# A change to a kernel

A Trainium2 kernel in Tile. Each change is traced through the code before it is run; then its result is given, and at the end why.

## The inputs

From the reference program:

~~~python
kernel_name = 'mk_macaron_d1_jaxref_r4_75b678'
_drawn_inputs = setup_inputs
def setup_inputs(seed: int=0):
    np.random.seed(seed)
    _w = jnp.asarray
    def _L0_attn_setup():
        import jax, jax.numpy as jnp
        import numpy as np
        D_MODEL = 256
        D_K = 256
        B = 4
        T = 512
        key = jax.random.key(seed)
        k_x, k_q, k_k, k_v = jax.random.split(key, 4)
        s = 1.0 / np.sqrt(D_MODEL)
        return {'x': jax.random.normal(k_x, (B, T, D_MODEL), dtype=jnp.float32), 'Wq': jax.random.normal(k_q, (D_MODEL, D_K), dtype=jnp.float32) * s, 'Wk': jax.random.normal(k_k, (D_MODEL, D_K), dtype=jnp.float32) * s, 'Wv': jax.random.normal(k_v, (D_MODEL, D_K), dtype=jnp.float32) * s}
    _L0_attn_in = _L0_attn_setup()
    def _L0_ffn_setup():
        import jax, jax.numpy as jnp
        import numpy as np
        BLOCK = 16
        _GRID = jnp.array([0.0, 0.5, 1.0, 1.5, 2.0, 3.0, 4.0, 6.0], dtype=jnp.float32)
        _MID = jnp.array([0.25, 0.75, 1.25, 1.75, 2.5, 3.5, 5.0], dtype=jnp.float32)
        def fp4_quant_dequant(x):
            shape = x.shape
            xb = x.reshape(shape[:-1] + (shape[-1] // BLOCK, BLOCK))
            scale = jnp.max(jnp.abs(xb), axis=-1, keepdims=True) / 6.0
            scale = jnp.maximum(scale, jnp.float32(1e-12))
            xn = xb / scale
            idx = jnp.searchsorted(_MID, jnp.abs(xn))
            q = _GRID[idx] * jnp.sign(xn) * scale
            return q.reshape(shape)
        def fp4_linear(x, w):
            xq = fp4_quant_dequant(x)
            wq = fp4_quant_dequant(w)
            return jnp.einsum('bsk,nk->bsn', xq, wq)
        key = jax.random.key(seed)
        k1, k2, k3, k4 = jax.random.split(key, 4)
        H, I = (256, 704)
        x = jax.random.normal(k1, (4, 1024, H), dtype=jnp.float32)
        w_gate = jax.random.normal(k2, (I, H), dtype=jnp.float32) * 0.02
        w_up = jax.random.normal(k3, (I, H), dtype=jnp.float32) * 0.02
        w_down = jax.random.normal(k4, (H, I), dtype=jnp.float32) * 0.02
        return {'x': x, 'w_gate': w_gate, 'w_up': w_up, 'w_down': w_down}
    _L0_ffn_in = _L0_ffn_setup()
    _d = {'L0_attn_x': _L0_attn_in['x'], 'L0_attn_Wq': _L0_attn_in['Wq'], 'L0_attn_Wk': _L0_attn_in['Wk'], 'L0_attn_Wv': _L0_attn_in['Wv'], 'L0_ffn_w_gate': _L0_ffn_in['w_gate'], 'L0_ffn_w_up': _L0_ffn_in['w_up'], 'L0_ffn_w_down': _L0_ffn_in['w_down']}
    _x0 = _d['L0_attn_x']
    _d['L0_attn_x'] = jax.random.normal(jax.random.fold_in(jax.random.key(seed), 1), (4, 2048, 256), dtype=_x0.dtype)
    del _x0
    return _d
def setup_inputs(seed=0):
    import zlib
    import numpy as np
    out = dict(_drawn_inputs(seed))
    spreads = {}
    factors = {}
    for name, (base, spread) in spreads.items():
        noise = np.random.default_rng([zlib.crc32(name.encode()), seed]).standard_normal(out[name].shape)
        drawn = base * np.exp(spread * noise) if base else spread * noise
        out[name] = jnp.asarray(drawn.astype(out[name].dtype))
    for name, factor in factors.items():
        out[name] = (out[name] * factor).astype(out[name].dtype)
    return out
~~~

## The kernel

This version passes the check below.

~~~python
import math
from contextlib import ExitStack
import concourse.bass as bass
import concourse.tile as tile
from concourse import mybir
from concourse._compat import with_exitstack
F32 = mybir.dt.float32
F16 = mybir.dt.float16
BF16 = mybir.dt.bfloat16
I32 = mybir.dt.int32
U16 = mybir.dt.uint16
AF = mybir.ActivationFunctionType
ALU = mybir.AluOpType
AX = mybir.AxisListType
PSUM = bass.MemoryType.PSUM
P = 128
D = 256
DF = 704
BLK = 16
KI = 2
KO = BLK // KI
XB = D // BLK
HB = DF // BLK
UH = DF // 2
G = 512
TPG = G // P
PPG = G // (2 * P)
NKD = 17
PB = 8
SLACK = 2
DOWN = 2.0**-14
NUDGE = 1.0 + 3.0 * 2.0**-10
ROUND = 1.5 * 2.0**32
UPB = 1.0 + 2.0**-22
FIX = 1.0 - 2.0**-21
C6 = UPB / 6.0
CLAMP = 1e-12 * UPB
EXPO = 0x7F800000
LN2 = 0.6931471805599453
def upper(ap):
    return ap.bitcast(BF16).rearrange("p (n two) -> p n two", two=2)[:, :, 1]
@with_exitstack
def macaron(ctx: ExitStack, tc: tile.TileContext, x, wqT, wkT, wv, wgu, wdn, out):
    nc = tc.nc
    V, S, T, GP, SY = nc.vector, nc.scalar, nc.tensor, nc.gpsimd, nc.sync
    B, N, _ = x.shape
    NG = N // G
    NPR = N // (2 * P)
    const = ctx.enter_context(tc.tile_pool(name="const", bufs=1))
    wguT = const.tile([P, 2, 2, 2 * DF], F16, name="wguT")
    wdT = const.tile([P, 2, NKD, P], F16, name="wdT")
    a16 = const.tile([P, 2, 2, D], F16, name="a16")
    wv16 = const.tile([P, 2, 2, D], F16, name="wv16")
    mask = const.tile([P, P], F32, name="mask")
    mhalf = const.tile([P, 2], F32, name="mhalf")
    GP.memset(mhalf, -0.5)
    GP.memset(mask, 0.0)
    GP.affine_select(
        out=mask, in_=mask, pattern=[[-1, P]], compare_op=ALU.is_ge, fill=-3.0e38,
        base=0, channel_multiplier=1,
    )
    MX_G, MX_U, MX_D, MX_V, MX_A = range(5)
    mx = const.tile([P, 5], F32, name="mx")
    eb = const.tile([P, 5], F32, name="eb")
    cw = const.tile([P, 5], F32, name="cw")
    cgu = const.tile([P, 2], F32, name="cgu")
    icu = const.tile([P, 1], F32, name="icu")
    kd = const.tile([P, 1], F32, name="kd")
    ksc = const.tile([P, 2], F32, name="ksc")
    kv = const.tile([P, 1], F32, name="kv")
    def quads(lo, hi):
        while lo < hi:
            c, p0 = divmod(lo, P)
            p1 = min(p0 + {0: 128, 32: 32, 64: 64, 96: 32}[p0], p0 + hi - lo)
            yield c, p0, p1
            lo += p1 - p0
    xp = ctx.enter_context(tc.tile_pool(name="xp", bufs=2))
    fx = ctx.enter_context(tc.tile_pool(name="fx", bufs=2))
    fh = ctx.enter_context(tc.tile_pool(name="fh", bufs=2))
    sm = ctx.enter_context(tc.tile_pool(name="sm", bufs=4))
    ps_gu = ctx.enter_context(tc.tile_pool(name="ps_gu", bufs=1, space=PSUM))
    ps_sc = ctx.enter_context(tc.tile_pool(name="ps_sc", bufs=2, space=PSUM))
    ps_o = ctx.enter_context(tc.tile_pool(name="ps_o", bufs=2, space=PSUM))
    kvp = ctx.enter_context(tc.tile_pool(name="kvp", bufs=5))
    ap_ = ctx.enter_context(tc.tile_pool(name="ap", bufs=2))
    gparts = [slice(0, 3), slice(3, 6), slice(6, 9), slice(9, 11)]
    gus = [ap_.tile([P, r.stop - r.start, D], F32, name="gu", tag="pT", bufs=4) for r in gparts]
    gwork = ap_.tile([P, N], F32, name="gwork", tag="sc")
    dwork = ap_.tile([P, N], F32, name="dwork", tag="sc")
    qk = kvp.tile([P, 2, 2, D], F32, name="qk", tag="xT")
    va = kvp.tile([P, 2, 2, D], F32, name="va", tag="vv")
    def carve(t, *shapes):
        at = 0
        for sh in shapes:
            n = math.prod(sh)
            v = t[:, at : at + n]
            yield v.rearrange("p (a b) -> p a b", a=sh[0]) if len(sh) == 2 else v
            at += n
    gf, gsx, gtw = carve(gwork, (11, D // 2), (11, XB), (11, XB * KI))
    dn, dsx, dinv, dtw, ginv = carve(dwork, (2, DF), (2, HB), (2, HB), (2, HB * KI), (11, XB))
    ident = const.tile([P, P], F32, name="ident")
    GP.memset(ident, 1.0)
    for sign in (1, -1):
        GP.affine_select(
            out=ident, in_=ident, pattern=[[-sign, P]], compare_op=ALU.is_ge, fill=0.0,
            base=0, channel_multiplier=sign,
        )
    own = const.tile([P, 2, 11], F32, name="own")
    GP.memset(own, 0.0)
    for k in range(2):
        for c, p0, p1 in quads(k * DF, (k + 1) * DF):
            GP.memset(own[p0:p1, k, c : c + 1], 1.0)
    def load_gu():
        for r, t in zip(gparts, gus):
            SY.dma_start(t, wgu.rearrange("(c p) d -> p c d", p=P)[:, r, :])
    def load_rest():
        SY.dma_start(dn, wdn.rearrange("(c p) d -> p c d", p=P))
        for t, w in ((qk[:, 0], wqT), (qk[:, 1], wkT), (va[:, 0], wv)):
            SY.dma_start(t, w.rearrange("(c p) d -> p c d", p=P))
    def norms(k, floor):
        n = k.stop - k.start
        across = ps_o.tile([P, 512], F32, name="po")
        T.transpose(across[:n, :P], mx[:, k], ident)
        top = sm.tile([P, 1], F32, name="mr")[:n]
        tops = const.tile([P, P], F32, name="tops")[:n]
        V.tensor_reduce(top, across[:n, :P], AX.X, ALU.max)
        V.tensor_scalar(tops, top.to_broadcast([n, P]), floor, None, ALU.max)
        back = ps_o.tile([P, 512], F32, name="po")
        T.transpose(back[:, :n], tops, ident[:n, :n])
        V.tensor_scalar(eb[:, k].bitcast(I32), back[:, :n].bitcast(I32), EXPO, None, ALU.bitwise_and)
        V.tensor_scalar(cw[:, k].bitcast(I32), eb[:, k].bitcast(I32), EXPO, None, ALU.bitwise_xor)
    def block_max(bm, w, nb):
        V.tensor_reduce(
            bm, w.rearrange("p r (o b i) -> p r b o i", b=nb, i=KI), AX.XY, ALU.max, apply_absolute_value=True
        )
    def times(dst, src, tw):
        n = tw.shape[1]
        ob = lambda ap: ap.rearrange("p r (o e) -> p r o e", o=KO)
        V.tensor_tensor(ob(dst), ob(src), tw[:, :, None, :].to_broadcast([P, n, KO, tw.shape[2]]), ALU.mult)
    def cut(w, f, inv, tw):
        flat = lambda ap: ap.rearrange("p r n -> p (r n)")
        _, n, nb = inv.shape
        S.copy(tw.rearrange("p r (b i) -> p r b i", i=KI), inv[:, :, :, None].to_broadcast([P, n, nb, KI]))
        times(w, w, tw)
        S.activation(flat(f), upper(flat(w)), AF.Copy, scale=DOWN * NUDGE)
        fr = flat(f).bitcast(U16)
        V.tensor_scalar(fr, fr, ROUND, ROUND, ALU.add, ALU.subtract)
    def factors(sx, rsc, tw):
        _, n, nb = sx.shape
        V.tensor_tensor(sx, sx, rsc, ALU.mult)
        V.tensor_scalar(
            tw.rearrange("p r (b i) -> p r b i", i=KI),
            sx[:, :, :, None].to_broadcast([P, n, nb, KI]), 2.0**24, None, ALU.mult,
        )
    def prepare_gu():
        rmx = sm.tile([P, 2, 11], F32, name="rmx", bufs=1)
        for r, t in zip(gparts, gus):
            block_max(gsx[:, r], t, XB)
        V.tensor_reduce(rmx[:, 1, :], gsx, AX.X, ALU.max)
        V.tensor_tensor(rmx[:, 0, :], rmx[:, 1, :], own[:, 0, :], ALU.mult)
        V.tensor_tensor(rmx[:, 1, :], rmx[:, 1, :], own[:, 1, :], ALU.mult)
        V.tensor_reduce(mx[:, 0:2], rmx, AX.X, ALU.max)
        norms(slice(MX_G, MX_U + 1), 6.0 * CLAMP)
        V.tensor_scalar(cgu, eb[:, 0:2], 2.0**-20 * FIX, None, ALU.mult)
        V.reciprocal(icu, cgu[:, 1:2])
        V.tensor_scalar(icu, icu, CLAMP, None, ALU.mult)
        rsc = sm.tile([P, 11], F32, name="rsc", bufs=1)
        V.tensor_scalar(rsc, own[:, 1, :], cw[:, 1:2], None, ALU.mult)
        V.scalar_tensor_tensor(rsc, own[:, 0, :], cw[:, 0:1], rsc, ALU.mult, ALU.add)
        V.tensor_scalar(gsx, gsx, C6, CLAMP, ALU.mult, ALU.max)
        gf16 = gf.bitcast(F16)
        for r, t in zip(gparts, gus):
            V.reciprocal(ginv[:, r], gsx[:, r])
            cut(t, gf16[:, r], ginv[:, r], gtw[:, r])
        factors(gsx, rsc[:, :, None].to_broadcast([P, 11, XB]), gtw)
        for i, (r, t) in enumerate(zip(gparts, gus)):
            times(t, gf16[:, r], gtw[:, r])
            n = r.stop - r.start
            wt = ps_gu.tile([P, 2, 512], F32, name="pg" if i % 2 else "pu")
            for c in range(n):
                for m in range(2):
                    T.transpose(wt[:, m, c * P : (c + 1) * P], t[:, c, m * P : (m + 1) * P], ident)
            hi, lo = (wguT[:, a, :, r.start * P : r.stop * P] for a in range(2))
            S.copy(hi, wt[:, :, : n * P])
            ins = V.tensor_tensor(lo, wt[:, :, : n * P], hi, ALU.subtract)
        return ins
    def prepare_dn():
        block_max(dsx, dn, HB)
        V.tensor_reduce(mx[:, MX_D : MX_D + 1], dsx, AX.XY, ALU.max)
        norms(slice(MX_D, MX_D + 1), 6.0 * CLAMP)
        V.tensor_tensor(kd, cgu[:, 1:2], eb[:, MX_D : MX_D + 1], ALU.mult)
        V.tensor_scalar(kd, kd, 2.0**-21 * FIX, None, ALU.mult)
        V.tensor_scalar(dsx, dsx, C6, CLAMP, ALU.mult, ALU.max)
        rows = [slice(0, 1), slice(1, 2)]
        fs = [ap_.tile([P, 1, DF], F16, name="df", tag="y16", bufs=3) for _ in rows]
        for r, f in zip(rows, fs):
            V.reciprocal(dinv[:, r], dsx[:, r])
            cut(dn[:, r], f, dinv[:, r], dtw[:, r])
        factors(dsx, cw[:, MX_D : MX_D + 1, None].to_broadcast([P, 2, HB]), dtw)
        for m, (r, f) in enumerate(zip(rows, fs)):
            w = ap_.tile([P, 1, DF + P // 2], F32, name="dw", tag="pp")
            times(w[:, :, :DF], f, dtw[:, r])
            w = w[:, 0, :]
            S.copy(w[:, DF:], w[:, : P // 2])
            starts = [i * P for i in range(6)] + [P // 2 + i * P for i in range(5)]
            for c0 in range(0, 11, 4):
                c1 = min(c0 + 4, 11)
                wt = ps_sc.tile([P, 512], F32, name="ps")
                for c in range(c0, c1):
                    T.transpose(wt[:, (c - c0) * P : (c - c0 + 1) * P], w[:, starts[c] : starts[c] + P], ident)
                hi = wdT[:, m, c0:c1, :].rearrange("p c t -> p (c t)")
                S.copy(hi, wt[:, : (c1 - c0) * P])
                if c0 < 6:
                    k = min(c1, 6) - c0
                    lo = wdT[:, m, 11 + c0 : 11 + c0 + k, :].rearrange("p c t -> p (c t)")
                    V.tensor_tensor(lo, wt[:, : k * P], hi[:, : k * P], ALU.subtract)
    def prepare_attn():
        qt, kt, vt, at = qk[:, 0], qk[:, 1], va[:, 0], va[:, 1]
        for m in range(2):
            pa = ps_o.tile([P, 512], F32, name="po")
            for c in range(2):
                T.matmul(pa[:, :D], qt[:, c, m * P : (m + 1) * P], kt[:, c, :], start=c == 0, stop=c == 1)
            S.copy(at[:, m, :], pa[:, :D])
        V.tensor_reduce(mx[:, MX_V : MX_V + 1], vt, AX.XY, ALU.max, apply_absolute_value=True)
        V.tensor_reduce(mx[:, MX_A : MX_A + 1], at, AX.XY, ALU.max, apply_absolute_value=True)
        norms(slice(MX_V, MX_A + 1), 1e-30)
        V.tensor_scalar(ksc[:, 0:1], eb[:, MX_A : MX_A + 1], 2.0**-21, None, ALU.mult)
        V.tensor_scalar(ksc[:, 1:2], eb[:, MX_A : MX_A + 1], -(2.0**-21), None, ALU.mult)
        V.tensor_scalar(kv, eb[:, MX_V : MX_V + 1], 2.0**-6, None, ALU.mult)
        c13 = sm.tile([P, 2], F32, name="c13", bufs=1)
        V.tensor_scalar(c13, cw[:, MX_V : MX_A + 1], 2.0**12, None, ALU.mult)
        for w16, w, k in ((wv16, vt, 0), (a16, at, 1)):
            S.activation(w16[:, 0, :, :], w, AF.Copy, scale=c13[:, k : k + 1])
            V.scalar_tensor_tensor(w16[:, 1, :, :], w, c13[:, k : k + 1], w16[:, 0, :, :], ALU.mult, ALU.subtract)
    def layernorm(xt, sums, pre, split=True):
        n = xt.shape[1]
        nm, sq, ve, rs, r2 = (sm.tile([P, 2], F32, name=pre + s)[:, :n] for s in ("nm", "sq", "ve", "rs", "r2"))
        xn = fx.tile([P, 2 * D], F32, name="xn", bufs=5)[:, : n * D]
        if split:
            xn = xn.rearrange("p (o j e) -> p o j e", o=KO, j=n)
            row = lambda j: (xn[:, :, j, :], xt[:, j, :].rearrange("p (o e) -> p o e", o=KO))
        else:
            xn = xn.rearrange("p (j d) -> p j d", j=n)
            row = lambda j: (xn[:, j, :], xt[:, j, :])
        if sums is None:
            sums = sm.tile([P, 2], F32, name=pre + "s")[:, :n]
            for j in range(n):
                out, src = row(j)
                S.activation(out, src, AF.Copy, accum_out=sums[:, j : j + 1])
        S.activation(nm, sums, AF.Copy, scale=-1.0 / D)
        for j in range(n):
            out, src = row(j)
            S.activation(out, src, AF.Square, bias=nm[:, j : j + 1], accum_out=sq[:, j : j + 1])
        GP.tensor_scalar(ve, sq, 1.0 / D, 1e-5, ALU.mult, ALU.add)
        GP.tensor_tensor(rs, ve, mhalf[:, :n], ALU.pow)
        GP.tensor_tensor(r2, rs, rs, ALU.mult)
        GP.tensor_tensor(r2, r2, ve, ALU.mult)
        GP.tensor_scalar(r2, r2, -0.5, 1.5, ALU.mult, ALU.add)
        GP.tensor_tensor(rs, rs, r2, ALU.mult)
        GP.tensor_tensor(nm, nm, rs, ALU.mult)
        for j in range(n):
            S.activation(*row(j), AF.Identity, bias=nm[:, j : j + 1], scale=rs[:, j : j + 1])
        return xn
    def blocks(v):
        return v.rearrange("p o j (b i) -> p (j b) o i", i=KI)
    def twice(v):
        _, n, nb = v.shape
        return v.rearrange("p j b -> p (j b)")[:, :, None].to_broadcast([P, n * nb, KI])
    def round_e2m1(v, inv, f):
        _, _, n, e = v.shape
        nb = e // KI
        V.tensor_tensor(
            v.rearrange("p o j (b i) -> p o (j b) i", i=KI),
            v.rearrange("p o j (b i) -> p o (j b) i", i=KI),
            inv.rearrange("p j b -> p (j b)")[:, None, :, None].to_broadcast([P, KO, n * nb, KI]),
            ALU.mult,
        )
        S.activation(f, upper(v.rearrange("p o j e -> p (o j e)")), AF.Copy, scale=DOWN * NUDGE)
        V.tensor_scalar(f.bitcast(U16), f.bitcast(U16), ROUND, ROUND, ALU.add, ALU.subtract)
    def halves(v, f, sh, sl):
        _, _, n, e = v.shape
        q = v.rearrange("p o j e -> p (o j e)").bitcast(F16).rearrange("p (j a o e) -> p j a o e", j=n, a=2, o=KO)
        for a, sc in ((0, sh), (1, sl)):
            V.tensor_tensor(
                q[:, :, a].rearrange("p j o e -> p o j e"),
                f.rearrange("p (o j e) -> p o j e", o=KO, j=n),
                sc.rearrange("p (j e) -> p j e", j=n)[:, None, :, :].to_broadcast([P, KO, n, e]),
                ALU.mult,
            )
        return q
    def ffn_x(xn):
        n = xn.shape[2]
        sx = sm.tile([P, 2, XB], F32, name="xs")[:, :n]
        inv = sm.tile([P, 2, XB], F32, name="xinv")[:, :n]
        sh = sm.tile([P, 2 * XB * KI], BF16, name="xsh")[:, : n * XB * KI]
        sl = sm.tile([P, 2 * XB * KI], F16, name="xsl")[:, : n * XB * KI]
        V.tensor_reduce(
            sx.rearrange("p j b -> p (j b)"), blocks(xn), AX.XY, ALU.max, apply_absolute_value=True
        )
        V.tensor_scalar(sx, sx, C6, CLAMP, ALU.mult, ALU.max)
        V.reciprocal(inv, sx)
        pairs = lambda ap: ap.rearrange("p (b i) -> p b i", i=KI)
        S.activation(pairs(sh), twice(sx), AF.Copy, scale=2.0**23)
        V.scalar_tensor_tensor(pairs(sl), twice(sx), 2.0**23, pairs(sh), ALU.mult, ALU.subtract)
        f = fx.tile([P, 2 * D], F16, name="xf")[:, : n * D]
        round_e2m1(xn, inv, f)
        q = halves(xn, f, sh, sl)
        qT = fx.tile([P, 8, P], F16, name="xqT")[:, : 4 * n]
        SY.dma_start_transpose(qT, q.rearrange("p j h o e -> p (j h o e)"))
        return qT
    def ffn_gu(qT):
        n = qT.shape[1] // 4
        h = fh.tile([P, 2 * DF], F32, name="h", bufs=4)[:, : n * DF].rearrange("p (o j e) -> p o j e", o=KO, j=n)
        for j in range(n):
            hj = h[:, :, j, :].rearrange("p (u o) e -> p u o e", u=2)
            by_u = lambda ap: ap[:, :, :UH].rearrange("p u (o e) -> p u o e", o=KO // 2)
            for k in range(2):
                pu = ps_gu.tile([P, 2, 512], F32, name="pu" if k else "pg")
                for u in range(2):
                    c0 = k * DF + u * UH
                    for m, (a, b) in enumerate(((0, 0), (0, 1), (1, 0))):
                        for c in range(2):
                            T.matmul(
                                pu[:, u, :UH], qT[:, 4 * j + 2 * a + c, :], wguT[:, b, c, c0 : c0 + UH],
                                start=m == 0 and c == 0, stop=m == 2 and c == 1,
                            )
                if k == 0:
                    silu(S.activation(hj, by_u(pu), AF.Silu, scale=cgu[:, 0:1]))
                else:
                    V.tensor_tensor(hj, hj, by_u(pu), ALU.mult)
        return h
    def ffn_h(h):
        n = h.shape[2]
        sx = sm.tile([P, 2, HB], F32, name="hs")[:, :n]
        inv = sm.tile([P, 2, HB], F32, name="hinv")[:, :n]
        sh = sm.tile([P, 2 * HB * KI], BF16, name="hsh")[:, : n * HB * KI]
        sl = sm.tile([P, 2 * HB * KI], F16, name="hsl")[:, : n * HB * KI]
        mt, et, pt = (sm.tile([P, 1], F32, name=s) for s in ("hmt", "het", "hpt"))
        V.tensor_reduce(
            sx.rearrange("p j b -> p (j b)"), blocks(h), AX.XY, ALU.max, apply_absolute_value=True
        )
        V.tensor_scalar(sx, sx, C6, icu, ALU.mult, ALU.max, accum_out=mt)
        V.reciprocal(inv, sx)
        f = fh.tile([P, 2 * DF], F16, name="hf", bufs=1)[:, : n * DF]
        round_e2m1(h, inv, f)
        V.tensor_scalar(et.bitcast(I32), mt.bitcast(I32), EXPO, None, ALU.bitwise_and)
        V.tensor_scalar(pt.bitcast(I32), et.bitcast(I32), EXPO, None, ALU.bitwise_xor)
        S.activation(pt, pt, AF.Copy, scale=2.0**22)
        pairs = lambda ap: ap.rearrange("p (b i) -> p b i", i=KI)
        S.activation(pairs(sh), twice(sx), AF.Copy, scale=pt)
        V.scalar_tensor_tensor(pairs(sl), twice(sx), pt, pairs(sh), ALU.mult, ALU.subtract)
        S.activation(et, et, AF.Copy, scale=kd)
        q = halves(h, f, sh, sl)
        hT = fh.tile([P, 2, 11, P], F16, name="hT", bufs=3)[:, :n]
        for j in range(n):
            SY.dma_start_transpose(hT[:, j, :, :], q[:, j].rearrange("p h o e -> p (h o e)"))
        return hT, et
    chunks = [(i, i) for i in range(5)] + [(i, 11 + i) for i in range(5)]
    chunks += [(5, 5), (5, 16)] + [(6 + i, 6 + i) for i in range(5)]
    def ffn_down(hT, et, xt, sums):
        for j in range(xt.shape[1]):
            po = ps_o.tile([P, 512], F32, name="po")
            for n, (a, b) in enumerate(chunks):
                T.matmul(
                    po[:, :D].rearrange("p (m o) -> p m o", m=2), hT[:, j, a, :], wdT[:, :, b, :],
                    start=n == 0, stop=n == NKD - 1,
                )
            V.scalar_tensor_tensor(
                xt[:, j, :], po[:, :D], et, xt[:, j, :], ALU.mult, ALU.add, accum_out=sums[:, j : j + 1]
            )
    def attn_x(xn, h0, xT):
        xs = fx.tile([P, 2, 2, D], F16, name="xs", bufs=1)
        S.activation(xs[:, :, 0, :], xn, AF.Copy, scale=2.0**11)
        V.scalar_tensor_tensor(xs[:, :, 1, :], xn, 2.0**11, xs[:, :, 0, :], ALU.mult, ALU.subtract)
        for j in range(2):
            t = h0 + j
            SY.dma_start_transpose(
                xT[:, :, :, t * P : (t + 1) * P].rearrange("p a b t -> p (a b) t"),
                xs[:, j].rearrange("p a d -> p (a d)"),
            )
    def attn_vy(h0, xT, vv, y16):
        pv = ps_o.tile([P, 2, D], F32, name="po")
        for j in range(2):
            for n, (xh, wh) in enumerate(((0, 0), (0, 1), (1, 0))):
                for c in range(2):
                    T.matmul(
                        pv[:, j, :], xT[:, xh, c, (h0 + j) * P : (h0 + j + 1) * P], wv16[:, wh, c, :],
                        start=n == 0 and c == 0, stop=n == 2 and c == 1,
                    )
        vh, vl = (vv[:, h0 : h0 + 2, a, :D] for a in range(2))
        S.activation(vh, pv, AF.Copy, scale=2.0**-18)
        V.scalar_tensor_tensor(vl, pv, 2.0**-18, vh, ALU.mult, ALU.subtract)
        cols = slice(h0 * P, (h0 + 2) * P)
        py = ps_o.tile([P, 2, D], F32, name="po")
        for m in range(2):
            for n, (ah, xh) in enumerate(((0, 0), (0, 1), (1, 0))):
                for c in range(2):
                    T.matmul(
                        py[:, m, :], a16[:, ah, c, m * P : (m + 1) * P], xT[:, xh, c, cols],
                        start=n == 0 and c == 0, stop=n == 2 and c == 1,
                    )
        S.activation(y16[:, 0], py, AF.Copy, scale=2.0**-18)
        V.scalar_tensor_tensor(y16[:, 1], py, 2.0**-18, y16[:, 0], ALU.mult, ALU.subtract)
    def attn_scores(q, j, xts, y16):
        L = (q + 1) * P
        sc = ap_.tile([P, N], F32, name="sc")
        mc = sm.tile([P, NG + 1], F32, name="mc")
        k = 0
        for s0 in range(0, L, G):
            w = min(G, L - s0)
            ps = ps_sc.tile([P, 512], F32, name="ps")
            for n, (yh, xh) in enumerate(((0, 0), (0, 1), (1, 0))):
                for dc in range(2):
                    T.matmul(
                        ps[:, :w], y16[:, yh, dc, j * P : (j + 1) * P], xts[s0 // G][:, xh, dc, :w],
                        start=n == 0 and dc == 0, stop=n == 2 and dc == 1,
                    )
            f = w if s0 + w < L else w - P
            if f:
                V.tensor_scalar(
                    sc[:, s0 : s0 + f], ps[:, :f], 1.0, None, ALU.mult, ALU.max, accum_out=mc[:, k : k + 1]
                )
                k += 1
            if f < w:
                V.tensor_tensor_reduce(
                    sc[:, L - P : L], ps[:, f:w], mask, 1.0, -3.0e38, ALU.add, ALU.max, accum_out=mc[:, k : k + 1]
                )
                k += 1
        nb = sm.tile([P, 1], F32, name="nb")
        mr = mc[:, 0:1]
        if k > 1:
            mr = sm.tile([P, 1], F32, name="mr")
            V.tensor_reduce(mr, mc[:, :k], AX.X, ALU.max)
        V.tensor_scalar(nb, mr, ksc[:, 1:2], 15.0 * LN2, ALU.mult, ALU.add)
        return sc, nb
    def attn_exp(q, sc, nb):
        L = (q + 1) * P
        softexp(S.activation(sc[:, :L], sc[:, :L], AF.Exp, bias=nb, scale=ksc[:, 0:1]))
        pTs = []
        for s0 in range(0, L // P, PB):
            n = min(PB, L // P - s0)
            pp = ap_.tile([P, 2, PB * P], F16, name="pp", bufs=2)
            pT = ap_.tile([P, 2, PB, P], F16, name="pT", bufs=4)
            es = sc[:, s0 * P : (s0 + n) * P]
            S.copy(pp[:, 0, : n * P], es)
            V.tensor_tensor(pp[:, 1, : n * P], es, pp[:, 0, : n * P], ALU.subtract)
            if n == PB:
                SY.dma_start_transpose(pT.rearrange("p a s q -> p (a s) q"), pp.rearrange("p a s -> p (a s)"))
            else:
                for hl in range(2):
                    SY.dma_start_transpose(pT[:, hl, :n, :], pp[:, hl, : n * P])
            pTs.append(pT)
        return pTs
    def attn_pv(q, pTs, vvs, xt, sums):
        nblk = q + 1
        po = ps_o.tile([P, 512], F32, name="po")
        for s in range(nblk):
            v = vvs[s // TPG]
            pT = pTs[s // PB]
            sb = s % TPG
            i = s % PB
            T.matmul(po[:, : D + 1], pT[:, 0, i, :], v[:, sb, 0, : D + 1], start=s == 0, stop=False)
            T.matmul(po[:, :D], pT[:, 0, i, :], v[:, sb, 1, :D], start=False, stop=False)
            T.matmul(po[:, : D + 1], pT[:, 1, i, :], v[:, sb, 0, : D + 1], start=False, stop=s == nblk - 1)
        rc = sm.tile([P, 1], F32, name="rc")
        V.reciprocal(rc, po[:, D : D + 1])
        V.tensor_tensor(rc, rc, kv, ALU.mult)
        V.scalar_tensor_tensor(xt, po[:, :D], rc, xt, ALU.mult, ALU.add, accum_out=sums)
    last = {"silu": None, "exp": [None] * SLACK}
    def nosync(ins, before):
        if before is not None:
            tc.add_manual_dep(
                ins.ins, before.ins.name,
                mybir.DependencyInfo(mybir.DependencyClass.NoSync, mybir.DependencyReason.DATA),
                reason="activation tables",
            )
    def silu(ins):
        nosync(ins, last["exp"][-SLACK])
        last["silu"] = ins
    def softexp(ins):
        nosync(ins, last["silu"])
        last["exp"].append(ins)
    prs = [(b, p) for b in range(B) for p in range(NPR)]
    nn = len(prs)
    xt, s1, s2, y16s, ln1, lna, ln2, qT1, qT2, h1, h2, hT1, hT2, scs, pTs, xts, vvs = ({} for _ in range(17))
    def rows(ap, n):
        b, p = prs[n]
        return ap[b, p * 2 * P : (p + 1) * 2 * P, :].rearrange("(j p) d -> p j d", p=P)
    def load(n):
        xt[n] = xp.tile([P, 2, D], F32, name="xt", bufs=12)
        SY.dma_start(xt[n], rows(x, n))
    def ln_first(n):
        ln1[n] = layernorm(xt[n], None, "f")
    def down1(n):
        s1[n] = sm.tile([P, 2], F32, name="s1")
        ffn_down(*hT1.pop(n), xt[n], s1[n])
    def lnattn(n):
        k = n // PPG
        if n == 0:
            prepare_attn()
        if n % PPG == 0:
            xts[k] = kvp.tile([P, 2, 2, G], F16, name="xT")
            vvs[k] = kvp.tile([P, TPG, 2, D + 2], F16, name="vv")
            GP.memset(vvs[k][:, :, 0, D : D + 1], 1.0)
        lna[n] = layernorm(xt[n], s1[n], "a", split=False)
    def xattn(n):
        attn_x(lna.pop(n), (n % PPG) * 2, xts[n // PPG])
    def vy(n):
        k = n // PPG
        y16s[n] = ap_.tile([P, 2, 2, 2 * P], F16, name="y16", bufs=3)
        attn_vy((n % PPG) * 2, xts[k], vvs[k], y16s[n])
    def ks(n):
        b, p = prs[n]
        return [b * NG + i for i in range(p // PPG + 1)]
    def scores(n, j):
        q = 2 * prs[n][1] + j
        scs[n, j] = attn_scores(q, j, [xts[k] for k in ks(n)], y16s[n])
    def exps(n, j):
        pTs[n, j] = attn_exp(2 * prs[n][1] + j, *scs.pop((n, j)))
    def pv(n, j):
        if j == 0:
            s2[n] = sm.tile([P, 2], F32, name="s2")
        attn_pv(2 * prs[n][1] + j, pTs.pop((n, j)), [vvs[k] for k in ks(n)], xt[n][:, j, :], s2[n][:, j : j + 1])
    def down2(n):
        s3 = sm.tile([P, 2], F32, name="s3")
        ffn_down(*hT2.pop(n), xt[n], s3)
        SY.dma_start(rows(out, n), xt[n])
    def x1(n):
        qT1[n] = ffn_x(ln1.pop(n))
    def x2(n):
        qT2[n] = ffn_x(ln2.pop(n))
    def gu1(n):
        h1[n] = ffn_gu(qT1.pop(n))
    def gu2(n):
        h2[n] = ffn_gu(qT2.pop(n))
    def hh1(n):
        if n == 0:
            prepare_dn()
        hT1[n] = ffn_h(h1.pop(n))
    def hh2(n):
        hT2[n] = ffn_h(h2.pop(n))
    def lnlast(n):
        ln2[n] = layernorm(xt[n], s2[n], "g")
    done = {(f, 0) for f in (load, ln_first, x1)} | {(load, 1)} | {(f, nn - 1) for f in (lnlast, x2, gu2, hh2, down2)}
    def at(n, f, *a):
        if 0 <= n < nn and (f, n) not in done:
            f(n, *a)
    def step(n):
        at(n, scores, 0)
        at(n - 2, x2)
        at(n, exps, 0)
        at(n - 1, pv, 1)
        at(n - 1, lnlast)
        at(n, scores, 1)
        at(n + 4, gu1)
        at(n + 6, load)
        at(n + 3, down1)
        at(n + 3, lnattn)
        at(n - 2, gu2)
        at(n + 6, ln_first)
        at(n + 2, xattn)
        at(n + 4, hh1)
        at(n, exps, 1)
        at(n - 3, down2)
        at(n + 5, x1)
        at(n + 2, vy)
        at(n, pv, 0)
        at(n - 2, hh2)
    load(0)
    load_gu()
    load(1)
    load_rest()
    ln_first(0)
    x1(0)
    with tc.issue_after(prepare_gu().ins):
        for n in range(-6, -3):
            step(n)
    for n in range(-3, nn):
        step(n)
    z = nn - 1
    one = lambda ap, j: ap[:, j : j + 1]
    lnz, qz, hz, tz = [], [], [], []
    for j in range(2):
        if (z, j) in scs:
            exps(z, j)
        if (z, j) in pTs:
            pv(z, j)
        lnz.append(layernorm(one(xt[z], j), one(s2[z], j), "g"))
    if z - 1 in ln2:
        x2(z - 1)
    qz.append(ffn_x(lnz[0]))
    if z - 2 in hT2:
        down2(z - 2)
    if z - 1 in qT2:
        gu2(z - 1)
    hz.append(ffn_gu(qz[0]))
    qz.append(ffn_x(lnz[1]))
    hz.append(ffn_gu(qz[1]))
    if z - 1 in h2:
        hh2(z - 1)
    tz.append(ffn_h(hz[0]))
    down2(z - 1)
    tz.append(ffn_h(hz[1]))
    for j in range(2):
        s3 = sm.tile([P, 2], F32, name="s3")
        ffn_down(*tz[j], one(xt[z], j), s3)
        SY.dma_start(one(rows(out, z), j), one(xt[z], j))
def _blocked(a, axis):
    import numpy as np
    a = np.moveaxis(np.asarray(a), axis, -1)
    s = a.shape
    a = a.reshape(s[:-1] + (s[-1] // BLK, KO, KI)).swapaxes(-2, -3).reshape(s)
    return np.ascontiguousarray(np.moveaxis(a, -1, axis))
def _unblocked(a):
    import numpy as np
    s = a.shape
    return np.ascontiguousarray(a.reshape(s[:-1] + (KO, s[-1] // BLK, KI)).swapaxes(-2, -3).reshape(s))
def layout(L0_attn_x, L0_attn_Wq, L0_attn_Wk, L0_attn_Wv, L0_ffn_w_gate, L0_ffn_w_up, L0_ffn_w_down):
    import numpy as np
    wg = _blocked(_blocked(L0_ffn_w_gate, 0), 1)
    wu = _blocked(_blocked(L0_ffn_w_up, 0), 1)
    return {
        "x": _blocked(L0_attn_x, 2),
        "wqT": np.ascontiguousarray(_blocked(L0_attn_Wq, 0).T),
        "wkT": np.ascontiguousarray(_blocked(L0_attn_Wk, 0).T),
        "wv": _blocked(_blocked(L0_attn_Wv, 0), 1),
        "wgu": np.concatenate([wg, wu]),
        "wdn": _blocked(_blocked(L0_ffn_w_down, 0), 1),
    }
def kernel(**inputs):
    import concourse.bacc as bacc
    from concourse.bass_utils import run_bass_kernel_spmd
    arrays = layout(**inputs)
    nc = bacc.Bacc("TRN2", target_bir_lowering=False, num_devices=1)
    aps = {k: nc.dram_tensor(k, a.shape, F32, kind="ExternalInput").ap() for k, a in arrays.items()}
    out = nc.dram_tensor("out", arrays["x"].shape, F32, kind="ExternalOutput").ap()
    with tile.TileContext(nc, schedule_with_timeline_sim=True) as tc:
        macaron(tc, out=out, **aps)
    r = run_bass_kernel_spmd(nc, [arrays], core_ids=[0])
    return _unblocked(r.results[0]["out"])
~~~

## The check

Each version is built for the chip and then run in the instruction-level simulator with its race detector on. The run must end, and the outputs must be finite and agree with the reference within bounds. A version can fail by a data race, a semaphore race, a deadlock, NaN or inf, wrong values, a read of memory that it has not written, or a refusal by the build. The simulator fills memory that was never written with NaN and refuses most reads of bytes that still belong to an earlier tile. Tile gives a tile its slot at its first write; tiles of one tag take their slots in the order in which the code first writes them, while other ready work may be reordered; a deadlock over slots is found when the kernel is built. The race detector takes semaphore waits and drains, with what follows from them, as order. Queue order serves between TensorE's matmuls and transposes, except in the row-tile case below; on another engine it does not order a compute instruction's write after an earlier compute instruction's read, whatever the distance. It also counts as data races, when nothing orders them, two engines on one PSUM bank and 32-partition quadrant, reads included; two matmuls from different row tiles of one tiling mode into one bank and quadrant; and two Pool instructions in which different Q7 cores both read or both write the same 16 partitions, the cores being counted from each operand's start partition. A wait on an engine's compute instruction covers its earlier compute instructions. Most reads of SBUF or PSUM bytes last written under another tensor's name are refused, padding included.

## Change 1, to the kernel above

~~~diff
--- before.py
+++ after.py
@@ -1,5 +1,7 @@
 import math
+import re
 from contextlib import ExitStack
+import numpy as np
 import concourse.bass as bass
 import concourse.tile as tile
 from concourse import mybir
@@ -37,16 +39,217 @@
 CLAMP = 1e-12 * UPB
 EXPO = 0x7F800000
 LN2 = 0.6931471805599453
+BYTES = {F32: 4, I32: 4, F16: 2, BF16: 2, U16: 2}
+SWITCH = 200
+class View:
+    def __init__(self, tile, at, parts, dtype, way):
+        self.tile, self.at, self.parts, self.dtype, self.way = tile, at, parts, dtype, way
+    @property
+    def shape(self):
+        return (self.parts, *self.at.shape[1:])
+    def _to(self, at, *step, parts=None, dtype=None):
+        return View(self.tile, at, parts or self.parts, dtype or self.dtype, (*self.way, step))
+    def __getitem__(self, key):
+        key = key if isinstance(key, tuple) else (key,)
+        parts = len(range(*key[0].indices(self.parts)))
+        return self._to(self.at[(slice(None), *key[1:])], "__getitem__", (key,), {}, parts=parts)
+    def rearrange(self, pattern, **sizes):
+        sides = [
+            [g.strip("()").split() for g in re.findall(r"\([^)]*\)|\w+", side)] for side in pattern.split("->")
+        ]
+        known = dict(sizes)
+        for names, n in zip(sides[0], self.at.shape):
+            free = [x for x in names if x not in known]
+            if free:
+                known[free[0]] = n // math.prod(known[x] for x in names if x in known)
+        flat = [[x for names in side for x in names] for side in sides]
+        at = self.at.reshape([known[x] for x in flat[0]]).transpose([flat[0].index(x) for x in flat[1]])
+        at = at.reshape([math.prod(known[x] for x in names) for names in sides[1]])
+        return self._to(at, "rearrange", (pattern,), sizes)
+    def bitcast(self, dtype):
+        at, k = self.at, BYTES[self.dtype] // BYTES[dtype]
+        if k > 1:
+            at = (at[..., None] + np.arange(k)).reshape(*at.shape[:-1], -1)
+        return self._to(at, "bitcast", (dtype,), {}, dtype=dtype)
+    def to_broadcast(self, shape):
+        return self._to(np.broadcast_to(self.at, (1, *shape[1:])), "to_broadcast", (shape,), {})
+    @property
+    def cover(self):
+        if not hasattr(self, "_cover"):
+            bits = np.zeros(self.tile.words, np.uint8)
+            for k in range(BYTES[self.dtype] // 2):
+                bits[self.at.ravel() + k] = 1
+            self._cover = int.from_bytes(np.packbits(bits).tobytes(), "big")
+        return self._cover
+    def real(self):
+        v = self.tile.real()
+        for name, args, kwargs in self.way:
+            v = getattr(v, name)(*args, **kwargs)
+        return v
+class Tile:
+    def __init__(self, pool, shape, dtype, name, tag, bufs):
+        self.pool, self.args, self.made = pool, (shape, dtype, name, tag, bufs), None
+        self.words = math.prod(shape[1:]) * BYTES[dtype] // 2
+        self.writes, self.reads, self.slot, self.first = [], [], (), None
+    def real(self):
+        if self.made is None:
+            shape, dtype, name, tag, bufs = self.args
+            self.made = self.pool.pool.tile(shape, dtype, name=name, tag=tag or name, bufs=bufs)
+        return self.made
+class Pool:
+    def __init__(self, pool, bufs, psum=False):
+        self.pool, self.bufs, self.psum, self.rings = pool, bufs, psum, {}
+    def tile(self, shape, dtype, name, tag=None, bufs=None):
+        t = Tile(self, shape, dtype, name, tag, bufs)
+        t.ring, t.n = self.rings.setdefault(tag or name, []), bufs or self.bufs
+        step = BYTES[dtype] // 2
+        at = (np.arange(math.prod(shape[1:])) * step).reshape(1, *shape[1:])
+        return View(t, at, shape[0], dtype, ())
+class Op:
+    pass
+class Record:
+    def __init__(self):
+        self.ops, self.shift = [], 0
+    def engine(self, name, real):
+        return _Engine(self, name, real)
+    def add(self, engine, real, method, args, kwargs):
+        op = Op()
+        op.engine, op.call, op.method, op.args, op.kwargs = engine, getattr(real, method), method, args, kwargs
+        outs = [kwargs[k] for k in ("out", "accum_out") if isinstance(kwargs.get(k), View)]
+        ins = [v for k, v in kwargs.items() if k not in ("out", "accum_out") and isinstance(v, View)]
+        rest = [v for v in args if isinstance(v, View)]
+        if "out" not in kwargs and isinstance(args[0], View):
+            outs, rest = [rest[0], *outs], rest[1:]
+        op.outs, op.ins = outs, ins + rest
+        op.index, op.deps, op.after = len(self.ops), {}, []
+        op.rank = op.index - self.shift
+        self._depend(op)
+        op.busy, op.late = self._cost(op)
+        op.table = next((f for f in (AF.Silu, AF.Exp) if f in args), None)
+        self.ops.append(op)
+        return op
+    def _depend(self, op):
+        def on(uses, cover, sums=False):
+            for u, c in uses:
+                if c & cover:
+                    op.deps[u] = op.deps.get(u, False) or not (sums and u.engine == "PE")
+        sums = op.method == "matmul" and not op.kwargs["start"]
+        for v in op.ins:
+            on(v.tile.writes, v.cover)
+        for v in op.outs:
+            t, c = v.tile, v.cover
+            if t.first is None:
+                if len(t.ring) >= t.n:
+                    old = t.ring[-t.n]
+                    t.slot = [u for u, _ in old.writes + old.reads]
+                t.last = t.ring[-1].first if t.ring else None
+                t.ring.append(t)
+                t.first = op
+            for u in t.slot:
+                op.deps[u] = True
+            u = t.last if t.first is op else t.first
+            if u not in (None, op):
+                op.deps.setdefault(u, False)
+            on(t.writes, c, sums)
+            on(t.reads, c)
+        for v in op.outs:
+            t, c = v.tile, v.cover
+            t.writes = [x for x in t.writes if x[1] & ~c] + [(op, c)]
+            t.reads = [x for x in t.reads if x[1] & ~c]
+        for v in op.ins:
+            v.tile.reads.append((op, v.cover))
+    def _cost(self, op):
+        size = lambda v: v.at.size
+        views = op.outs + op.ins
+        n = max(map(size, views[:1] + (op.ins[:1] if op.method == "tensor_reduce" else [])))
+        psum = any(v.tile.pool.psum for v in views)
+        accum = isinstance(op.kwargs.get("accum_out"), View)
+        if op.engine == "PE":
+            t = (max(n, 64) / 2.4 + 2.2) * (4 if op.ins[0].dtype == F32 else 1)
+            return t, t + 65
+        if op.engine == "SP":
+            if op.method == "dma_start_transpose":
+                return 1240, 2250 + max(0, n - 500) * 1.2
+            return 490, 2900
+        if op.engine == "POOL":
+            t = 110 if op.method == "memset" else 850 if ALU.pow in op.args else 350
+            return t, t
+        if op.engine == "ACT":
+            t = 95 + n * (0.75 if psum else 0.833) + 90 * accum
+            t += 90 * any(isinstance(op.kwargs.get(k), View) for k in ("scale", "bias"))
+            return t, t + 105
+        fast = not psum and all(BYTES[v.dtype] == 2 for v in views)
+        if op.method == "reciprocal":
+            t = 60 + 6.25 * n
+        else:
+            t = 65 + n * (1.042 if not fast else 0.26 if op.method == "tensor_scalar" else 0.52) + 65 * accum
+        return t, t + 95
+    def order(self):
+        for op in self.ops:
+            for u in op.after:
+                op.deps.setdefault(u, False)
+            op.users, op.left, op.ready = [], len(op.deps), 0.0
+        for op in self.ops:
+            for u in op.deps:
+                u.users.append(op)
+        free = dict.fromkeys(("PE", "ACT", "DVE", "POOL", "SP"), 0.0)
+        waiting = {e: [] for e in free}
+        for op in self.ops:
+            if not op.left:
+                waiting[op.engine].append(op)
+        table, out = None, []
+        while len(out) < len(self.ops):
+            best = None
+            for e, ops in waiting.items():
+                if ops:
+                    t = max(free[e], min(op.ready for op in ops))
+                    if best is None or t < best[0]:
+                        best = (t, e)
+            t, e = best
+            now = [op for op in waiting[e] if op.ready <= t]
+            if e == "ACT":
+                op = min(now, key=lambda o: o.rank + SWITCH * (o.table is not None and o.table != table))
+                if op.table is not None and op.table != table:
+                    table, t = op.table, t + 1290
+            else:
+                op = min(now, key=lambda o: o.rank)
+            waiting[e].remove(op)
+            out.append(op)
+            op.start, free[e] = t, t + op.busy
+            for u in op.users:
+                u.ready = max(u.ready, t + op.late + 24 if u.deps[op] else t + op.busy)
+                u.left -= 1
+                if not u.left:
+                    waiting[u.engine].append(u)
+        return out
+    def emit(self, ops):
+        for op in ops:
+            real = lambda v: v.real() if isinstance(v, View) else v
+            op.call(*map(real, op.args), **{k: real(v) for k, v in op.kwargs.items()})
+class _Engine:
+    def __init__(self, record, name, real):
+        self._of = (record, name, real)
+    def __getattr__(self, method):
+        record, name, real = self._of
+        return lambda *args, **kwargs: record.add(name, real, method, args, kwargs)
 def upper(ap):
     return ap.bitcast(BF16).rearrange("p (n two) -> p n two", two=2)[:, :, 1]
 @with_exitstack
 def macaron(ctx: ExitStack, tc: tile.TileContext, x, wqT, wkT, wv, wgu, wdn, out):
     nc = tc.nc
-    V, S, T, GP, SY = nc.vector, nc.scalar, nc.tensor, nc.gpsimd, nc.sync
+    rec = Record()
+    V, S, T, GP, SY = (
+        rec.engine(name, real)
+        for name, real in (
+            ("DVE", nc.vector), ("ACT", nc.scalar), ("PE", nc.tensor), ("POOL", nc.gpsimd), ("SP", nc.sync)
+        )
+    )
+    def pool(name, bufs, **kw):
+        return Pool(ctx.enter_context(tc.tile_pool(name=name, bufs=bufs, **kw)), bufs, "space" in kw)
     B, N, _ = x.shape
     NG = N // G
     NPR = N // (2 * P)
-    const = ctx.enter_context(tc.tile_pool(name="const", bufs=1))
+    const = pool("const", 1)
     wguT = const.tile([P, 2, 2, 2 * DF], F16, name="wguT")
     wdT = const.tile([P, 2, NKD, P], F16, name="wdT")
     a16 = const.tile([P, 2, 2, D], F16, name="a16")
@@ -74,15 +277,15 @@
             p1 = min(p0 + {0: 128, 32: 32, 64: 64, 96: 32}[p0], p0 + hi - lo)
             yield c, p0, p1
             lo += p1 - p0
-    xp = ctx.enter_context(tc.tile_pool(name="xp", bufs=2))
-    fx = ctx.enter_context(tc.tile_pool(name="fx", bufs=2))
-    fh = ctx.enter_context(tc.tile_pool(name="fh", bufs=2))
-    sm = ctx.enter_context(tc.tile_pool(name="sm", bufs=4))
-    ps_gu = ctx.enter_context(tc.tile_pool(name="ps_gu", bufs=1, space=PSUM))
-    ps_sc = ctx.enter_context(tc.tile_pool(name="ps_sc", bufs=2, space=PSUM))
-    ps_o = ctx.enter_context(tc.tile_pool(name="ps_o", bufs=2, space=PSUM))
-    kvp = ctx.enter_context(tc.tile_pool(name="kvp", bufs=5))
-    ap_ = ctx.enter_context(tc.tile_pool(name="ap", bufs=2))
+    xp = pool("xp", 2)
+    fx = pool("fx", 2)
+    fh = pool("fh", 2)
+    sm = pool("sm", 4)
+    ps_gu = pool("ps_gu", 1, space=PSUM)
+    ps_sc = pool("ps_sc", 2, space=PSUM)
+    ps_o = pool("ps_o", 2, space=PSUM)
+    kvp = pool("kvp", 5)
+    ap_ = pool("ap", 2)
     gparts = [slice(0, 3), slice(3, 6), slice(6, 9), slice(9, 11)]
     gus = [ap_.tile([P, r.stop - r.start, D], F32, name="gu", tag="pT", bufs=4) for r in gparts]
     gwork = ap_.tile([P, N], F32, name="gwork", tag="sc")
@@ -182,8 +385,7 @@
                     T.transpose(wt[:, m, c * P : (c + 1) * P], t[:, c, m * P : (m + 1) * P], ident)
             hi, lo = (wguT[:, a, :, r.start * P : r.stop * P] for a in range(2))
             S.copy(hi, wt[:, :, : n * P])
-            ins = V.tensor_tensor(lo, wt[:, :, : n * P], hi, ALU.subtract)
-        return ins
+            V.tensor_tensor(lo, wt[:, :, : n * P], hi, ALU.subtract)
     def prepare_dn():
         block_max(dsx, dn, HB)
         V.tensor_reduce(mx[:, MX_D : MX_D + 1], dsx, AX.XY, ALU.max)
@@ -378,27 +580,33 @@
                 xT[:, :, :, t * P : (t + 1) * P].rearrange("p a b t -> p (a b) t"),
                 xs[:, j].rearrange("p a d -> p (a d)"),
             )
+    def behind(first, op):
+        if first:
+            op.after.append(first)
+        return op
     def attn_vy(h0, xT, vv, y16):
         pv = ps_o.tile([P, 2, D], F32, name="po")
+        mm = None
         for j in range(2):
             for n, (xh, wh) in enumerate(((0, 0), (0, 1), (1, 0))):
                 for c in range(2):
-                    T.matmul(
+                    mm = behind(mm, T.matmul(
                         pv[:, j, :], xT[:, xh, c, (h0 + j) * P : (h0 + j + 1) * P], wv16[:, wh, c, :],
                         start=n == 0 and c == 0, stop=n == 2 and c == 1,
-                    )
+                    ))
         vh, vl = (vv[:, h0 : h0 + 2, a, :D] for a in range(2))
         S.activation(vh, pv, AF.Copy, scale=2.0**-18)
         V.scalar_tensor_tensor(vl, pv, 2.0**-18, vh, ALU.mult, ALU.subtract)
         cols = slice(h0 * P, (h0 + 2) * P)
         py = ps_o.tile([P, 2, D], F32, name="po")
+        mm = None
         for m in range(2):
             for n, (ah, xh) in enumerate(((0, 0), (0, 1), (1, 0))):
                 for c in range(2):
-                    T.matmul(
+                    mm = behind(mm, T.matmul(
                         py[:, m, :], a16[:, ah, c, m * P : (m + 1) * P], xT[:, xh, c, cols],
                         start=n == 0 and c == 0, stop=n == 2 and c == 1,
-                    )
+                    ))
         S.activation(y16[:, 0], py, AF.Copy, scale=2.0**-18)
         V.scalar_tensor_tensor(y16[:, 1], py, 2.0**-18, y16[:, 0], ALU.mult, ALU.subtract)
     def attn_scores(q, j, xts, y16):
@@ -467,19 +675,12 @@
         V.tensor_tensor(rc, rc, kv, ALU.mult)
         V.scalar_tensor_tensor(xt, po[:, :D], rc, xt, ALU.mult, ALU.add, accum_out=sums)
     last = {"silu": None, "exp": [None] * SLACK}
-    def nosync(ins, before):
-        if before is not None:
-            tc.add_manual_dep(
-                ins.ins, before.ins.name,
-                mybir.DependencyInfo(mybir.DependencyClass.NoSync, mybir.DependencyReason.DATA),
-                reason="activation tables",
-            )
-    def silu(ins):
-        nosync(ins, last["exp"][-SLACK])
-        last["silu"] = ins
-    def softexp(ins):
-        nosync(ins, last["silu"])
-        last["exp"].append(ins)
+    def silu(op):
+        op.after = [u for u in (last["exp"][-SLACK],) if u]
+        last["silu"] = op
+    def softexp(op):
+        op.after = [u for u in (last["silu"],) if u]
+        last["exp"].append(op)
     prs = [(b, p) for b in range(B) for p in range(NPR)]
     nn = len(prs)
     xt, s1, s2, y16s, ln1, lna, ln2, qT1, qT2, h1, h2, hT1, hT2, scs, pTs, xts, vvs = ({} for _ in range(17))
@@ -541,7 +742,7 @@
         hT2[n] = ffn_h(h2.pop(n))
     def lnlast(n):
         ln2[n] = layernorm(xt[n], s2[n], "g")
-    done = {(f, 0) for f in (load, ln_first, x1)} | {(load, 1)} | {(f, nn - 1) for f in (lnlast, x2, gu2, hh2, down2)}
+    done = {(ln_first, 3), (load, 3),(ln_first,4),(load,4)} | {(f, 0) for f in (load, ln_first, x1)} | {(load, 1)} | {(f, nn - 1) for f in (lnlast, x2, gu2, hh2, down2)}
     def at(n, f, *a):
         if 0 <= n < nn and (f, n) not in done:
             f(n, *a)
@@ -572,9 +773,13 @@
     load_rest()
     ln_first(0)
     x1(0)
-    with tc.issue_after(prepare_gu().ins):
-        for n in range(-6, -3):
-            step(n)
+    prepare_gu()
+    for n in range(-6, -3):
+        step(n)
+    load(3)
+    load(4)
+    ln_first(3)
+    ln_first(4)
     for n in range(-3, nn):
         step(n)
     z = nn - 1
@@ -605,18 +810,17 @@
         s3 = sm.tile([P, 2], F32, name="s3")
         ffn_down(*tz[j], one(xt[z], j), s3)
         SY.dma_start(one(rows(out, z), j), one(xt[z], j))
+    with tc.manual_schedule():
+        rec.emit(rec.order())
 def _blocked(a, axis):
-    import numpy as np
     a = np.moveaxis(np.asarray(a), axis, -1)
     s = a.shape
     a = a.reshape(s[:-1] + (s[-1] // BLK, KO, KI)).swapaxes(-2, -3).reshape(s)
     return np.ascontiguousarray(np.moveaxis(a, -1, axis))
 def _unblocked(a):
-    import numpy as np
     s = a.shape
     return np.ascontiguousarray(a.reshape(s[:-1] + (KO, s[-1] // BLK, KI)).swapaxes(-2, -3).reshape(s))
 def layout(L0_attn_x, L0_attn_Wq, L0_attn_Wk, L0_attn_Wv, L0_ffn_w_gate, L0_ffn_w_up, L0_ffn_w_down):
-    import numpy as np
     wg = _blocked(_blocked(L0_ffn_w_gate, 0), 1)
     wu = _blocked(_blocked(L0_ffn_w_up, 0), 1)
     return {
~~~

### Trace

1. The diff in order.
- Imports: `re` and `np` at module level.
- New `View`, `Tile`, `Pool`, `Op`, `Record`, `_Engine`: calls are recorded, dependencies are built per 2-byte word, a list schedule is computed, and the calls are emitted in that order.
- `V, S, T, GP, SY` become recorders, and all pools become wrappers with the same `bufs`.
- `prepare_gu` returns nothing, so the `issue_after` block goes.
- `behind` chains the matmuls of `attn_vy` (tag `po`).
- `silu`/`softexp` set `op.after` in place of `add_manual_dep`.
- `done` gains load and ln_first for 3 and 4, which are called explicitly between steps -4 and -3 (tags `xt`, `xn`, `f*`).
- The end emits under `tc.manual_schedule()`. The local numpy imports go.

2. Views: does the index model follow the access patterns? `upper` on F32 `[P, n]`: `bitcast(BF16)` gives k = 2 and 2n word indices, and `[:, :, 1]` takes the odd ones. That matches the upper half of each word. In `rearrange`, "p (o j e) -> p o j e" with o=8 and j=1 or 2 gives the free e as n divided by the known product. `p` is set to 1 from `at.shape[0]`, while the real call replays the original strings on the real tile. Partitions are ignored in `cover`, which only adds dependencies. Closed.

3. Outputs and inputs: `op.outs` takes `args[0]`, or `out=`, plus `accum_out`. For `affine_select`, `out` is in kwargs and `in_` goes to the inputs. For `S.activation(..., scale=pt)` the scale is a kwarg View, so it is an input. For `V.tensor_scalar(sx, sx, C6, icu, ..., accum_out=mt)`, `icu` is in `rest`, so it is an input. DRAM operands are not Views. No write is lost.

4. PSUM groups: `pv[:, j, :]` for j=0,1 shares one 2 KiB bank. The Trainium skill's PSUM page says a `first_mm` matmul clears the bits of the whole bank on its quadrants, so interleaving the two groups would lose partial sums. `behind` receives the previous matmul and `mm` is reassigned on each trip, which makes one chain of 12. In `ffn_gu` each u has its own bank, and the six matmuls overlap in cover, so they chain. `attn_pv` overlaps in columns :D at every matmul. Groups stay whole.

5. Early 3 and 4, tag `xn` with 5 slots: first writes run ln_first 0,1,2,3,4, then lnattn(0) in step -3, which takes the slot of ln1[0]; `x1(0)` is already recorded. lnattn(1) in step -2 takes ln1[1] (x1(1) in step -4). In step -1 lnattn(2) takes ln1[2] (x1(2) in step -3) and ln_first(5) takes ln1[3] (x1(3) in step -2). In step 0 lnattn(3) takes ln1[4] (x1(4) in step -1). `xt` has 12 slots and keeps its order. Closed.

6. Slot dependencies: `t.slot = [u for u, _ in old.writes + old.reads]` is taken when the new tile's first write is recorded. Question: does any old tile have an accessor recorded later? Under the former scheduling, other ready work could be moved ahead of a write waiting for its slot. Here emission order is fixed by `rec.order()`, which knows only the recorded dependencies. Each ring therefore needs checking.

7. `pT`, 4 slots: exps(n,0) in step n comes before pv(n-1,1), whose at most two tiles are the latest in the ring, so the slots four back belong to pv(n-1,0), already recorded. `y16`, 3 slots: vy(n+2) takes the slot of n-1, whose scores are recorded. `sc`, 2 slots: the older one has been consumed by its exps. `xT`, 5 slots: xts[5] is first written in xattn(10), step 8, and xts[0] is last read by scores(7,1) in step 7. These close.

8. `vv`, 5 slots: the first write is not in vy but in lnattn, `GP.memset(vvs[k][:, :, 0, D : D + 1], 1.0)`. The ring is va (load_rest), v0 (lnattn(0)), v1 (2), v2 (4), v3 (6), v4 (8), v5 (10). v4 takes va, whose readers are in prepare_attn. For v5 the ring has six entries and `t.ring[-5]` is v0. lnattn(10) is `at(n + 3, lnattn)` in step 7.

9. Who still reads v0? N=2048, so NPR=8 and NG=4; pair 7 is b=0, p=7, and `ks(7)` is groups 0 to 3. pv(7,0) stands at the end of step 7, after lnattn. pv(7,1) is `at(n - 1, pv, 1)` of step 8. Both read `vvs[0]` for s=0..3, and both are recorded after the memset. `v5.slot` holds only v0's accessors up to pv(6,1). v0..v3 are all live until pv(7,1) and v4 holds the fifth slot, so six live tiles need five slots.

10. Could `order()` still place the memset after pv(7,1) by luck? Its inputs are ready once pv(6,1)'s matmuls on v0 and v4's first write are over. exps(7,1) writes two `pT` tiles in the slots of exps(6,1) (16 blocks, PB=8), so those transposes wait for pv(6,1), and the model charges at least 2250 ns for them before pv(7,1) can start. POOL operations cost 350 or 850 in the model, and the gaps inside a layernorm chain (`t + op.late + 24`) leave it free at once, so a ready 110 ns memset goes in. The memset is emitted before pv(7,1).

11. Consequence: at emission v5's first write asks for a slot of tag `vv` while v0 still has readers later in the fixed order. The release of v0 depends on those readers. A write that comes before pv(7,1) in the emitted order needs a slot that only pv(7,1) frees, which is a circle if work that pv(7,1) waits for stands behind that write on POOL.

12. Remaining places: `silu`/`softexp` keep the same pairs as before and refer only to earlier operations, so the list scheduler itself cannot stall. The semantics of `manual_schedule` are not printed; its name and the rule that a slot is given at first write are what steps 10 and 11 use.

13. Weighing: the arithmetic and early-load hunks hold. The memset of vvs[5] ahead of the last reads of vvs[0] follows from the printed order and from the timing model with wide margin. The forecast is a deadlock over the `vv` slots at build; the doubt left is how the builder treats a fixed order.

Verdict before the run: it deadlocks (chance of passing: 30 in 100).

### Result

The version deadlocked.

~~~text
DeadlockException: Deadlock detected!
Tile vv_4298 (needed by I-4299, InstMemset from kernel.py::228) is waiting for a slot of tag 'vv' (without tag= or offset=, a tile's tag is its name) of pool 'kvp' (bufs=5); all of that tag's slots are held by vv_143, vv_147, vv_149, vv_159, vv_830.
Tile pg_4540 (needed by I-4541, InstMatmult from kernel.py::228) is waiting for a slot of tag 'pg' (without tag= or offset=, a tile's tag is its name) of pool 'ps_gu' (bufs=1); all of that tag's slots are held by pg_4458.
If the tiles on a line above must be live at the same time, raise bufs= for their tag or give some of them another tag.
  line 841, in kernel: with tile.TileContext(nc, schedule_with_timeline_sim=True) as tc:
~~~

## Trying a fix

Steps 8 to 11 found this fault: `vv_4298` is vvs[5], whose memset is I-4299. The five holders fit vvs[0] to vvs[4], `vv_830` being the last. Its first write belongs in `vy(10)`, recorded in step 8 after `pv(7,1)`.

~~~diff
--- before.py
+++ after.py
@@ -702,6 +702,4 @@
         if n % PPG == 0:
             xts[k] = kvp.tile([P, 2, 2, G], F16, name="xT")
-            vvs[k] = kvp.tile([P, TPG, 2, D + 2], F16, name="vv")
-            GP.memset(vvs[k][:, :, 0, D : D + 1], 1.0)
         lna[n] = layernorm(xt[n], s1[n], "a", split=False)
     def xattn(n):
@@ -709,4 +707,7 @@
     def vy(n):
         k = n // PPG
+        if n % PPG == 0:
+            vvs[k] = kvp.tile([P, TPG, 2, D + 2], F16, name="vv")
+            GP.memset(vvs[k][:, :, 0, D : D + 1], 1.0)
         y16s[n] = ap_.tile([P, 2, 2, 2 * P], F16, name="y16", bufs=3)
         attn_vy((n % PPG) * 2, xts[k], vvs[k], y16s[n])
~~~

The slot list of vvs[5] now includes both reads by pair 7, and vvs[9] and vvs[13] follow pairs 15 and 23 alike. No buffer is added. The `pg` wait looks like a consequence, since each `pg` tile is read before the next is recorded. The remaining risk is a different fault in the fixed order that this deadlock hid, since no run has yet got past the build. Chance of passing: 85 in 100.

The patched version passed the check.

The run confirms that with the first write of `vv` in `vy` the build completes and the check passes, though not on a chip. No `pg` wait remains. The patch cures the fault for the check. It gives up recording the memset ahead of the `pv` reads. A sixth slot would be needed only where the emitted order also keeps the memset ahead of them; with those reads in the slot list, five slots serve from either place. `t.slot` in `_depend` is still copied at the first write, so a later reader of an old tile would again be missed; that is the other place to mend.

## Why change 1 failed

The rule, from the check, is that a tile takes its slot at its first write, and that slot must have been released by its previous owner. A list copied at recording time can name only the uses recorded until then. In the original kernel the same memset stood before the same reads, but Tile's scheduler could run other ready work ahead of a write that waited for its slot. The deadlock indicates that `manual_schedule` keeps the emitted order.

On a chip. The build stops while the instructions are being ordered, so no program exists and nothing reaches a chip.

The trace in hindsight. Steps 8 and 9 decided it, and they hold. Step 7 is inexact on `pT`: where the rows before have one tile each, the slot four back belongs to an older row than that of `pv(n-1,0)`, but its reads are recorded too, so the ring still closes.

Step 10 supplied the ordering by the cost model: at least 2250 for the transposes that `pv(7,1)` needs, against 110 for the memset. Steps 12 and 13 left open how the builder treats a fixed order, since `manual_schedule` is not printed. The first run settled that for a first write whose slot is still held. The `pg` wait was not foreseen; it went away with the `vv` wait in the patched version, which agrees with its being a consequence.

To carry over. When a kernel computes its own emission order from recorded operations, check for each tag whether the previous owner of a slot gains readers recorded after the new tile's first write, including an early memset; a dependency list copied at that write misses them.
